# Dense-feature placement in the top MLP input: moved from one step per batch part to one step per 128-row tile of `zt`, with first-layer waits per tile

A Trainium2 kernel in raw Bass, reviewed for correctness before it was run.

## The reference

~~~python
import numpy as np
import jax
import jax.numpy as jnp
def _softmax(x, axis=-1):
    return jax.nn.softmax(x, axis=axis)
def _gelu(x):
    return jax.nn.gelu(x, approximate=True)
def _silu(x):
    return jax.nn.silu(x)
def _sigmoid(x):
    return jax.nn.sigmoid(x)
def _layernorm(x, axis=-1, eps=1e-05):
    m = jnp.mean(x, axis=axis, keepdims=True)
    v = jnp.var(x, axis=axis, keepdims=True)
    return (x - m) / jnp.sqrt(v + eps)
def _scatter_add(tgt, idx, src, axis=0):
    return tgt.at[idx].add(src)
def _segment_sum(src, seg, n):
    return jax.ops.segment_sum(src, seg, n)
kernel_name = 'mk_dlrm_tower_d1_rec_r8_74e773'
def setup_inputs(seed: int=0):
    np.random.seed(seed)
    _w = jnp.asarray
    def _rec_inputs():
        import jax
        import jax.numpy as jnp
        _tk = jax.random.key(seed)
        dense_ctx = jax.random.normal(jax.random.fold_in(_tk, 190), (2048, 16), jnp.float32)
        ids = jnp.stack([jax.random.randint(jax.random.fold_in(_tk, 200 + f), (2048,), 0, v, jnp.int32) for f, v in enumerate([125000, 1000, 1250, 1000, 12500, 12500, 12500, 125000, 12500, 12500, 12500, 1000, 1250, 1250, 12500, 1250, 1250, 1000, 1250, 1000, 1250, 1000, 1000, 12500, 1000, 12500, 1250, 1000, 1000, 1250, 1250, 1000])], axis=1)
        tbl_0 = 0.05 * jax.random.normal(jax.random.fold_in(_tk, 500 + 0), (125000, 64), jnp.float32)
        tbl_1 = 0.05 * jax.random.normal(jax.random.fold_in(_tk, 500 + 1), (1000, 64), jnp.float32)
        tbl_2 = 0.05 * jax.random.normal(jax.random.fold_in(_tk, 500 + 2), (1250, 64), jnp.float32)
        tbl_3 = 0.05 * jax.random.normal(jax.random.fold_in(_tk, 500 + 3), (1000, 64), jnp.float32)
        tbl_4 = 0.05 * jax.random.normal(jax.random.fold_in(_tk, 500 + 4), (12500, 64), jnp.float32)
        tbl_5 = 0.05 * jax.random.normal(jax.random.fold_in(_tk, 500 + 5), (12500, 64), jnp.float32)
        tbl_6 = 0.05 * jax.random.normal(jax.random.fold_in(_tk, 500 + 6), (12500, 64), jnp.float32)
        tbl_7 = 0.05 * jax.random.normal(jax.random.fold_in(_tk, 500 + 7), (125000, 64), jnp.float32)
        tbl_8 = 0.05 * jax.random.normal(jax.random.fold_in(_tk, 500 + 8), (12500, 64), jnp.float32)
        tbl_9 = 0.05 * jax.random.normal(jax.random.fold_in(_tk, 500 + 9), (12500, 64), jnp.float32)
        tbl_10 = 0.05 * jax.random.normal(jax.random.fold_in(_tk, 500 + 10), (12500, 64), jnp.float32)
        tbl_11 = 0.05 * jax.random.normal(jax.random.fold_in(_tk, 500 + 11), (1000, 64), jnp.float32)
        tbl_12 = 0.05 * jax.random.normal(jax.random.fold_in(_tk, 500 + 12), (1250, 64), jnp.float32)
        tbl_13 = 0.05 * jax.random.normal(jax.random.fold_in(_tk, 500 + 13), (1250, 64), jnp.float32)
        tbl_14 = 0.05 * jax.random.normal(jax.random.fold_in(_tk, 500 + 14), (12500, 64), jnp.float32)
        tbl_15 = 0.05 * jax.random.normal(jax.random.fold_in(_tk, 500 + 15), (1250, 64), jnp.float32)
        tbl_16 = 0.05 * jax.random.normal(jax.random.fold_in(_tk, 500 + 16), (1250, 64), jnp.float32)
        tbl_17 = 0.05 * jax.random.normal(jax.random.fold_in(_tk, 500 + 17), (1000, 64), jnp.float32)
        tbl_18 = 0.05 * jax.random.normal(jax.random.fold_in(_tk, 500 + 18), (1250, 64), jnp.float32)
        tbl_19 = 0.05 * jax.random.normal(jax.random.fold_in(_tk, 500 + 19), (1000, 64), jnp.float32)
        tbl_20 = 0.05 * jax.random.normal(jax.random.fold_in(_tk, 500 + 20), (1250, 64), jnp.float32)
        tbl_21 = 0.05 * jax.random.normal(jax.random.fold_in(_tk, 500 + 21), (1000, 64), jnp.float32)
        tbl_22 = 0.05 * jax.random.normal(jax.random.fold_in(_tk, 500 + 22), (1000, 64), jnp.float32)
        tbl_23 = 0.05 * jax.random.normal(jax.random.fold_in(_tk, 500 + 23), (12500, 64), jnp.float32)
        tbl_24 = 0.05 * jax.random.normal(jax.random.fold_in(_tk, 500 + 24), (1000, 64), jnp.float32)
        tbl_25 = 0.05 * jax.random.normal(jax.random.fold_in(_tk, 500 + 25), (12500, 64), jnp.float32)
        tbl_26 = 0.05 * jax.random.normal(jax.random.fold_in(_tk, 500 + 26), (1250, 64), jnp.float32)
        tbl_27 = 0.05 * jax.random.normal(jax.random.fold_in(_tk, 500 + 27), (1000, 64), jnp.float32)
        tbl_28 = 0.05 * jax.random.normal(jax.random.fold_in(_tk, 500 + 28), (1000, 64), jnp.float32)
        tbl_29 = 0.05 * jax.random.normal(jax.random.fold_in(_tk, 500 + 29), (1250, 64), jnp.float32)
        tbl_30 = 0.05 * jax.random.normal(jax.random.fold_in(_tk, 500 + 30), (1250, 64), jnp.float32)
        tbl_31 = 0.05 * jax.random.normal(jax.random.fold_in(_tk, 500 + 31), (1000, 64), jnp.float32)
        _rk = jax.random.fold_in(_tk, 7)
        W_top1 = 0.0441942 * jax.random.normal(jax.random.fold_in(_tk, 801), (512, 512), jnp.float32)
        W_top2 = 0.0441942 * jax.random.normal(jax.random.fold_in(_tk, 802), (512, 256), jnp.float32)
        W_top3 = 0.0625 * jax.random.normal(jax.random.fold_in(_tk, 803), (256, 1), jnp.float32)
        b_top1 = jnp.zeros((512,), jnp.float32)
        b_top2 = jnp.zeros((256,), jnp.float32)
        return (dense_ctx, ids, tbl_0, tbl_1, tbl_2, tbl_3, tbl_4, tbl_5, tbl_6, tbl_7, tbl_8, tbl_9, tbl_10, tbl_11, tbl_12, tbl_13, tbl_14, tbl_15, tbl_16, tbl_17, tbl_18, tbl_19, tbl_20, tbl_21, tbl_22, tbl_23, tbl_24, tbl_25, tbl_26, tbl_27, tbl_28, tbl_29, tbl_30, tbl_31, W_top1, b_top1, W_top2, b_top2, W_top3)
    dense_ctx, ids, tbl_0, tbl_1, tbl_2, tbl_3, tbl_4, tbl_5, tbl_6, tbl_7, tbl_8, tbl_9, tbl_10, tbl_11, tbl_12, tbl_13, tbl_14, tbl_15, tbl_16, tbl_17, tbl_18, tbl_19, tbl_20, tbl_21, tbl_22, tbl_23, tbl_24, tbl_25, tbl_26, tbl_27, tbl_28, tbl_29, tbl_30, tbl_31, W_top1, b_top1, W_top2, b_top2, W_top3 = _rec_inputs()
    def _L0_rec_setup():
        import jax, jax.numpy as jnp
        import numpy as np
        B = 256
        NUM_FIELDS = 32
        EMBED = 64
        P = NUM_FIELDS * (NUM_FIELDS - 1) // 2
        _ROW, _COL = np.triu_indices(NUM_FIELDS, k=1)
        ROW_IDX = jnp.asarray(_ROW, dtype=jnp.int32)
        COL_IDX = jnp.asarray(_COL, dtype=jnp.int32)
        key = jax.random.key(seed)
        k1, k2 = jax.random.split(key)
        emb_inputs = jax.random.normal(k1, (B, NUM_FIELDS, EMBED), dtype=jnp.float32)
        fan_in = P * EMBED
        fan_out = EMBED
        std = float(np.sqrt(2.0 / (fan_in + fan_out)))
        kernel = jax.random.normal(k2, (EMBED, P, EMBED), dtype=jnp.float32) * std
        return {'emb_inputs': emb_inputs, 'kernel': kernel}
    _L0_rec_all = _L0_rec_setup()
    _L0_rec_in = {k: v for k, v in _L0_rec_all.items() if k in ('kernel',)}
    del _L0_rec_all
    return {'dense_ctx': dense_ctx, 'ids': ids, 'tbl_0': tbl_0, 'tbl_1': tbl_1, 'tbl_2': tbl_2, 'tbl_3': tbl_3, 'tbl_4': tbl_4, 'tbl_5': tbl_5, 'tbl_6': tbl_6, 'tbl_7': tbl_7, 'tbl_8': tbl_8, 'tbl_9': tbl_9, 'tbl_10': tbl_10, 'tbl_11': tbl_11, 'tbl_12': tbl_12, 'tbl_13': tbl_13, 'tbl_14': tbl_14, 'tbl_15': tbl_15, 'tbl_16': tbl_16, 'tbl_17': tbl_17, 'tbl_18': tbl_18, 'tbl_19': tbl_19, 'tbl_20': tbl_20, 'tbl_21': tbl_21, 'tbl_22': tbl_22, 'tbl_23': tbl_23, 'tbl_24': tbl_24, 'tbl_25': tbl_25, 'tbl_26': tbl_26, 'tbl_27': tbl_27, 'tbl_28': tbl_28, 'tbl_29': tbl_29, 'tbl_30': tbl_30, 'tbl_31': tbl_31, 'W_top1': W_top1, 'b_top1': b_top1, 'W_top2': W_top2, 'b_top2': b_top2, 'W_top3': W_top3, 'L0_rec_kernel': _L0_rec_in['kernel']}
def reference(dense_ctx, ids, tbl_0, tbl_1, tbl_2, tbl_3, tbl_4, tbl_5, tbl_6, tbl_7, tbl_8, tbl_9, tbl_10, tbl_11, tbl_12, tbl_13, tbl_14, tbl_15, tbl_16, tbl_17, tbl_18, tbl_19, tbl_20, tbl_21, tbl_22, tbl_23, tbl_24, tbl_25, tbl_26, tbl_27, tbl_28, tbl_29, tbl_30, tbl_31, W_top1, b_top1, W_top2, b_top2, W_top3, L0_rec_kernel):
    import jax
    import jax.numpy as jnp
    def _L0_rec_ref(emb_inputs, kernel):
        import jax, jax.numpy as jnp
        import numpy as np
        B = 256
        NUM_FIELDS = 32
        EMBED = 64
        P = NUM_FIELDS * (NUM_FIELDS - 1) // 2
        _ROW, _COL = np.triu_indices(NUM_FIELDS, k=1)
        ROW_IDX = jnp.asarray(_ROW, dtype=jnp.int32)
        COL_IDX = jnp.asarray(_COL, dtype=jnp.int32)
        p = emb_inputs[:, ROW_IDX]
        q = emb_inputs[:, COL_IDX]
        return jnp.einsum('bne,hne,bnh->bn', p, kernel, q)
    e = jnp.stack([tbl_0[ids[:, 0]], tbl_1[ids[:, 1]], tbl_2[ids[:, 2]], tbl_3[ids[:, 3]], tbl_4[ids[:, 4]], tbl_5[ids[:, 5]], tbl_6[ids[:, 6]], tbl_7[ids[:, 7]], tbl_8[ids[:, 8]], tbl_9[ids[:, 9]], tbl_10[ids[:, 10]], tbl_11[ids[:, 11]], tbl_12[ids[:, 12]], tbl_13[ids[:, 13]], tbl_14[ids[:, 14]], tbl_15[ids[:, 15]], tbl_16[ids[:, 16]], tbl_17[ids[:, 17]], tbl_18[ids[:, 18]], tbl_19[ids[:, 19]], tbl_20[ids[:, 20]], tbl_21[ids[:, 21]], tbl_22[ids[:, 22]], tbl_23[ids[:, 23]], tbl_24[ids[:, 24]], tbl_25[ids[:, 25]], tbl_26[ids[:, 26]], tbl_27[ids[:, 27]], tbl_28[ids[:, 28]], tbl_29[ids[:, 29]], tbl_30[ids[:, 30]], tbl_31[ids[:, 31]]], axis=1)
    z = _L0_rec_ref(e, L0_rec_kernel)
    z = z.reshape(z.shape[0], -1)
    h = jnp.concatenate([z, dense_ctx], axis=1)
    h = jnp.maximum(h @ W_top1 + b_top1, 0.0)
    h = jnp.maximum(h @ W_top2 + b_top2, 0.0)
    y = h @ W_top3
    return y
_drawn_inputs = setup_inputs
def setup_inputs(seed=0):
    import zlib
    import numpy as np
    out = dict(_drawn_inputs(seed))
    spreads = {'b_top1': (0.0, 0.1), 'b_top2': (0.0, 0.1)}
    factors = {'tbl_0': 8.0,
     'tbl_1': 8.0,
     'tbl_2': 8.0,
     'tbl_3': 8.0,
     'tbl_4': 8.0,
     'tbl_5': 8.0,
     'tbl_6': 8.0,
     'tbl_7': 8.0,
     'tbl_8': 8.0,
     'tbl_9': 8.0,
     'tbl_10': 8.0,
     'tbl_11': 8.0,
     'tbl_12': 8.0,
     'tbl_13': 8.0,
     'tbl_14': 8.0,
     'tbl_15': 8.0,
     'tbl_16': 8.0,
     'tbl_17': 8.0,
     'tbl_18': 8.0,
     'tbl_19': 8.0,
     'tbl_20': 8.0,
     'tbl_21': 8.0,
     'tbl_22': 8.0,
     'tbl_23': 8.0,
     'tbl_24': 8.0,
     'tbl_25': 8.0,
     'tbl_26': 8.0,
     'tbl_27': 8.0,
     'tbl_28': 8.0,
     'tbl_29': 8.0,
     'tbl_30': 8.0,
     'tbl_31': 8.0,
     'L0_rec_kernel': 8.0}
    for name, (base, spread) in spreads.items():
        noise = np.random.default_rng([zlib.crc32(name.encode()), seed]).standard_normal(out[name].shape)
        drawn = base * np.exp(spread * noise) if base else spread * noise
        out[name] = jnp.asarray(drawn.astype(out[name].dtype))
    for name, factor in factors.items():
        out[name] = (out[name] * factor).astype(out[name].dtype)
    return out
~~~

## The kernel before

This version passed the check below.

~~~python
from contextlib import ExitStack
import numpy as np
import concourse.bass as bass
from concourse import mybir
BATCH = 2048
FIELDS = 32
EMBED = 64
DENSE = 16
HID1 = 512
HID2 = 256
P = 128
PARTS = [512, 1024, 512]
WIDE = max(PARTS)
BANK = 512
STEPS = FIELDS - 1
PAIRS = FIELDS // 2
STAGES = 4
PRODUCTS = 8
GROUP = 4
K_COLS = FIELDS * EMBED
F32 = mybir.dt.float32
F32R = mybir.dt.float32r
I32 = mybir.dt.int32
ALU = mybir.AluOpType
ACTF = mybir.ActivationFunctionType
PART_AT = [sum(PARTS[:n]) for n in range(len(PARTS))]
CHUNKS = [w // BANK for w in PARTS]
BLOCKS = [w // P for w in PARTS]
assert sum(PARTS) == BATCH
def tiles_of(j):
    return (j + 1) // 2
def tiles_until(j):
    return sum(tiles_of(s) for s in range(1, j + 1))
TILES = tiles_until(STEPS)
SUM_ROWS = TILES * 2
KTILES = SUM_ROWS // P
KTILE = TILES // KTILES
GROUPS = TILES // GROUP
assert SUM_ROWS == HID1 and SUM_ROWS % P == 0
def tile_number(n, j, p):
    return n * TILES + tiles_until(j - 1) + p
def step_number(n, j):
    return n * STEPS + j - 1
def pair_number(n, p):
    return n * PAIRS + p
def sums_until(n, g, c):
    return GROUPS * sum(CHUNKS[:n]) + g * CHUNKS[n] + c + 1
def pair_index(i, j):
    return i * (FIELDS - 1) - i * (i - 1) // 2 + (j - i - 1)
def sum_row(t):
    return t // KTILE, 32 * (t % GROUP) + 2 * (t % KTILE // GROUP)
def rows_of_top1():
    rows, spare = np.zeros(SUM_ROWS, np.int64), []
    for j in range(1, FIELDS):
        for p in range(tiles_of(j)):
            q, at = sum_row(tile_number(0, j, p))
            for s in range(2):
                if 2 * p + s < j:
                    rows[P * q + at + s] = pair_index(2 * p + s, j)
                else:
                    rows[P * q + at + s] = FIELDS * (FIELDS - 1) // 2 + len(spare)
                    spare.append(P * q + at + s)
    assert len(spare) == DENSE
    return rows, spare
def k_at(j):
    return j * (j - 1) // 2
def k_cols(j):
    return 2 * tiles_of(j) * EMBED
def make_plan():
    plan = [("turn", 0, 0), ("k_hi", 1), ("k_lo", 1), ("split", 0, 0), ("feed", 0, 1), ("turn", 0, 1), ("split", 0, 1)]
    waiting = []
    for n in range(len(PARTS)):
        sums = [(g, c) for g in range(GROUPS) for c in range(CHUNKS[n])]
        def sum_next():
            g, c = sums.pop(0)
            plan.append(("sum", n, g, c))
            if (g + 1) * GROUP % KTILE == 0 and c == CHUNKS[n] - 1:
                plan.append(("z", n, (g + 1) * GROUP // KTILE - 1))
        for j in range(1, FIELDS):
            if j < STEPS:
                plan.append(("feed", n, j + 1))
            elif n + 1 < len(PARTS):
                pass
            if n == 0 and j < STEPS:
                plan.append(("k_hi", j + 1))
            if j >= 3:
                for _ in range(2):
                    if waiting:
                        plan.append(waiting.pop(0))
            last = tiles_of(j) - 1
            turned = None
            if j % 2 == 0 and j // 2 + 1 < PAIRS:
                turned, turn_at, split_at = (n, j // 2 + 1), min(3, last), min(6, last)
            elif j == STEPS and n + 1 < len(PARTS):
                turned, turn_at, split_at = (n + 1, 0), 6, 10
            for p in range(last + 1):
                plan.append(("tile", n, j, p))
                t = tiles_until(j - 1) + p
                while sums and t >= GROUP * (sums[0][0] + 1) + (1 if sums[0][1] == 0 else 3):
                    sum_next()
                if n == 0 and j < STEPS and p == min(2, last):
                    plan.append(("k_lo", j + 1))
                if turned and p == turn_at:
                    plan.append(("turn", *turned))
                if turned and p == split_at:
                    plan.append(("split", *turned))
        if n + 1 < len(PARTS):
            plan.append(("feed", n + 1, 1))
            plan.append(("turn", n + 1, 1))
        while sums:
            sum_next()
        if n + 1 < len(PARTS):
            plan.append(("split", n + 1, 1))
        plan.append(("dense", n))
        for c in range(CHUNKS[n]):
            waiting += [("mlp", n, c, 1, m) for m in range(HID1 // P)]
            waiting += [("mlp", n, c, 2, m) for m in range(HID2 // P)]
            waiting += [("mlp", n, c, 3, 0)]
    return plan + waiting
PLAN = make_plan()
UNITS = [x[1:] for x in PLAN if x[0] == "mlp"]
SLOTTED, _part = [[] for _ in PARTS], 0
for _x in PLAN:
    if _x[0] == "tile":
        _part = _x[1]
    if _x[0] in ("tile", "mlp"):
        SLOTTED[_part].append(_x)
SLOT_OF = {x: (n, k) for n, xs in enumerate(SLOTTED) for k, x in enumerate(xs)}
def tower_kernel(nc, dense_t, ids, tables, k_rec, w1, b1, w2, b2, w3, out):
    _, spare_rows = rows_of_top1()
    ctx = ExitStack()
    with ctx:
        def sb(name, shape, dt=F32):
            return ctx.enter_context(nc.sbuf_tensor(name, shape, dt))
        def sem(name):
            return ctx.enter_context(nc.semaphore(name))
        k_store = nc.dram_tensor("k_store", [FIELDS, P, K_COLS], F32, kind="Internal").ap()
        pair_emb = sb("pair_emb", [P, PAIRS * WIDE])
        pair_hi = sb("pair_hi", [P, WIDE], F32R)
        pair_lo = sb("pair_lo", [P, WIDE], F32R)
        emb_hi = sb("emb_hi", [P, 2, WIDE], F32R)
        emb_lo = sb("emb_lo", [P, 2, WIDE], F32R)
        k_split = sb("k_split", [P, 2, K_COLS], F32R)
        product = sb("product", [P, PRODUCTS, WIDE])
        stage = sb("stage", [P, STAGES, max(BLOCKS), 2, EMBED])
        zt = sb("zt", [P, KTILES, WIDE])
        h1 = sb("h1", [P, HID1 // P, BANK])
        h2 = sb("h2", [P, HID2 // P, BANK])
        w1_sb = sb("w1_sb", [P, KTILES, HID1])
        w2_sb = sb("w2_sb", [P, HID1 // P, HID2])
        w3_sb = sb("w3_sb", [P, HID2 // P])
        b1_sb = sb("b1_sb", [P, HID1 // P])
        b2_sb = sb("b2_sb", [P, HID2 // P])
        ids_sb = sb("ids_sb", [P, BATCH // P, FIELDS], I32)
        ident = sb("ident", [P, P])
        ones_sel = sb("ones_sel", [P, 62])
        zeros = sb("zeros", [P, EMBED])
        y_sb = sb("y_sb", [1, BATCH])
        raw_at = PAIRS * PARTS[0]
        assert raw_at + 2 * K_COLS <= PAIRS * WIDE
        k_raw = pair_emb[:, raw_at:raw_at + 2 * K_COLS].rearrange("p (s n) -> p s n", s=2)
        def pair_cols(n, p):
            return pair_emb[:, p * PARTS[n]:(p + 1) * PARTS[n]]
        products_ps = ctx.enter_context(nc.psum_tensor("products_ps", [P, 4 * BANK], F32))
        turned_ps = ctx.enter_context(nc.psum_tensor("turned_ps", [P, WIDE], F32))
        sums_ps = ctx.enter_context(nc.psum_tensor("sums_ps", [P, WIDE], F32))
        def slots(n):
            return 4 // CHUNKS[n]
        def slot_ps(x):
            n, k = SLOT_OF[x]
            return products_ps[:, k % slots(n) * PARTS[n]:(k % slots(n) + 1) * PARTS[n]]
        ids_in = sem("ids_in")
        weights_in = sem("weights_in")
        consts = sem("consts")
        ident_cleared = sem("ident_cleared")
        sel_cleared = sem("sel_cleared")
        gathered = [sem(f"gathered{s}") for s in range(STAGES)]
        pair_turned = sem("pair_turned")
        pair_ready = sem("pair_ready")
        hi_ready = sem("hi_ready")
        lo_ready = sem("lo_ready")
        emb_fed = [sem(f"emb_fed{s}") for s in range(2)]
        k_raw_in = [sem(f"k_raw_in{s}") for s in range(2)]
        k_hi_ready = sem("k_hi_ready")
        k_lo_ready = sem("k_lo_ready")
        k_stored = [sem(f"k_stored{s}") for s in range(2)]
        k_loaded = [sem(f"k_loaded{s}") for s in range(2)]
        tile_made = sem("tile_made")
        multiplied = sem("multiplied")
        summed = sem("summed")
        z_copied = sem("z_copied")
        dense_placed = sem("dense_placed")
        unit_made = sem("unit_made")
        unit_kept = sem("unit_kept")
        y_out = sem("y_out")
        def gathers_until(n, p):
            r = pair_number(n, p)
            return sum(2 * BLOCKS[x // PAIRS] for x in range(r % STAGES, r + 1, STAGES))
        def feeds_until(s):
            return 4 * (s // 2 + 1)
        def k_loads_until(s):
            return sum(1 for x in range(STEPS, s + 1) if x % 2 == s % 2)
        def stores_until(j):
            return sum(1 for x in range(1, j + 1) if x % 2 == j % 2)
        def tiles_before_step(s):
            n, j = s // STEPS, s % STEPS + 1
            return n * TILES + tiles_until(j)
        block = ctx.enter_context(nc.Block())
        @block.sync
        def _(sp):
            def load_k_raw(j):
                if j >= 3:
                    sp.wait_ge(k_lo_ready, j - 2)
                src = k_rec[:, k_at(j):k_at(j) + j, :].rearrange("(a h) n e -> a h (n e)", a=1)
                sp.dma_start(k_raw[:, j % 2, 0:j * EMBED],
                             src.broadcast_to([2, EMBED, j * EMBED])).then_inc(k_raw_in[j % 2], 16)
            sp.dma_start(ids_sb[:, :, :], ids).then_inc(ids_in, 16)
            load_k_raw(1)
            load_k_raw(2)
            sp.dma_start(w1_sb[:, :, :], w1.rearrange("(q p) n -> p q n", p=P)).then_inc(weights_in, 16)
            sp.dma_start(w2_sb[:, :, :], w2.rearrange("(q p) n -> p q n", p=P)).then_inc(weights_in, 16)
            with nc.allow_non_contiguous_dma(reason="a few hundred values"):
                sp.dma_start(w3_sb[:, :], w3.rearrange("(q p) o -> p (q o)", p=P)).then_inc(weights_in, 16)
                sp.dma_start(b1_sb[:, :], b1.rearrange("(q p) -> p q", p=P)).then_inc(weights_in, 16)
                sp.dma_start(b2_sb[:, :], b2.rearrange("(q p) -> p q", p=P)).then_inc(weights_in, 16)
            for what, *x in PLAN:
                if what == "feed":
                    n, j = x
                    s, w = step_number(n, j), PARTS[n]
                    if s >= 2:
                        sp.wait_ge(tile_made, tiles_before_step(s - 2))
                    if n >= 1:
                        if s == STEPS:
                            sp.wait_ge(k_stored[0], 16 * stores_until(STEPS - 1))
                            sp.wait_ge(k_stored[1], 16 * stores_until(STEPS))
                        sp.dma_start(k_split[:, s % 2, 0:k_cols(j)].bitcast(F32),
                                     k_store[j, :, 0:k_cols(j)]).then_inc(k_loaded[s % 2], 16)
                    sp.wait_ge(lo_ready, pair_number(n, j // 2) + 1)
                    own = slice(EMBED * (j % 2), EMBED * (j % 2) + EMBED)
                    for part, to in ((pair_hi, emb_hi), (pair_lo, emb_lo)):
                        for rows in range(2):
                            sp.dma_start(to[EMBED * rows:EMBED * (rows + 1), s % 2, 0:w].bitcast(F32),
                                         part[own, 0:w].bitcast(F32)).then_inc(emb_fed[s % 2], 16)
                elif what == "k_lo":
                    j, = x
                    sp.wait_ge(k_lo_ready, j)
                    sp.dma_start(k_store[j, :, 0:k_cols(j)],
                                 k_split[:, step_number(0, j) % 2, 0:k_cols(j)].bitcast(F32)).then_inc(k_stored[j % 2], 16)
                    if j + 2 <= STEPS:
                        load_k_raw(j + 2)
                elif what == "dense":
                    n, = x
                    sp.wait_ge(z_copied, KTILES * (n + 1))
                    for d, row in enumerate(spare_rows):
                        sp.dma_start(zt[row % P:row % P + 1, row // P, 0:PARTS[n]],
                                     dense_t[d:d + 1, PART_AT[n]:PART_AT[n] + PARTS[n]]).then_inc(dense_placed, 16)
            sp.wait_ge(unit_kept, len(UNITS))
            sp.dma_start(out, y_sb[:, :]).then_inc(y_out, 16)
            sp.wait_ge(y_out, 16)
        @block.gpsimd
        def _(pool):
            nc.gpsimd.memset(ident[:, :], 0.0).then_inc(ident_cleared, 1)
            pool.wait_ge(ident_cleared, 1)
            nc.gpsimd.affine_select(out=ident[:, :], in_=ident[:, :], compare_op=ALU.not_equal, fill=1.0,
                                    base=0, pattern=[[-1, P]], channel_multiplier=1).then_inc(consts, 1)
            pool.wait_ge(ids_in, 16)
            for n in range(len(PARTS)):
                for p in range(PAIRS):
                    r = pair_number(n, p)
                    if r >= STAGES:
                        pool.wait_ge(pair_turned, r - STAGES + 1)
                    for f in range(2):
                        for t in range(BLOCKS[n]):
                            nc.gpsimd.indirect_dma_start(
                                stage[:, r % STAGES, t, f, :], None, tables[2 * p + f],
                                bass.IndirectOffsetOnAxis(
                                    ap=ids_sb[:, PART_AT[n] // P + t, 2 * p + f:2 * p + f + 1], axis=0),
                            ).then_inc(gathered[r % STAGES], 16)
        @block.scalar
        def _(act):
            act.wait_ge(consts, 4)
            for what, *x in PLAN:
                if what == "k_hi":
                    j, = x
                    s = step_number(0, j)
                    if j % 2 == 1:
                        cols = slice(j * EMBED, (j + 1) * EMBED)
                    if j >= 3:
                        act.wait_ge(tile_made, tiles_until(j - 2))
                        act.wait_ge(k_stored[j % 2], 16 * stores_until(j - 2))
                    if j % 2 == 1:
                        nc.scalar.activation(k_split[:, s % 2, cols], zeros[:, :], ACTF.Copy)
                    act.wait_ge(k_raw_in[j % 2], 16 * stores_until(j))
                    nc.scalar.activation(k_split[:, s % 2, 0:j * EMBED], k_raw[:, j % 2, 0:j * EMBED],
                                         ACTF.Copy).then_inc(k_hi_ready, 1)
                elif what == "turn":
                    n, p = x
                    r, w = pair_number(n, p), PARTS[n]
                    act.wait_ge(pair_turned, r + 1)
                    if n >= 1:
                        covered = min(PAIRS, -(-(p + 1) * w // PARTS[n - 1]))
                        act.wait_ge(multiplied, tile_number(n - 1, STEPS, covered - 1) + 1)
                    nc.scalar.activation(pair_cols(n, p), turned_ps[:, 0:w], ACTF.Copy).then_inc(pair_ready, 1)
                    if r >= 1:
                        before = step_number((r - 1) // PAIRS, 2 * ((r - 1) % PAIRS) + 1)
                        act.wait_ge(emb_fed[before % 2], 16 * feeds_until(before))
                        if before >= 1 and (r - 1) % PAIRS:
                            act.wait_ge(emb_fed[(before - 1) % 2], 16 * feeds_until(before - 1))
                    nc.scalar.activation(pair_hi[:, 0:w], turned_ps[:, 0:w], ACTF.Copy).then_inc(hi_ready, 1)
                elif what == "z":
                    n, q = x
                    act.wait_ge(summed, sums_until(n, GROUPS // KTILES * (q + 1) - 1, CHUNKS[n] - 1))
                    if n >= 1 and q == 0:
                        act.wait_ge(unit_made, UNITS.index((n - 1, CHUNKS[n - 1] - 1, 1, HID1 // P - 1)) + 1)
                    nc.scalar.activation(zt[:, q, 0:PARTS[n]], sums_ps[:, 0:PARTS[n]], ACTF.Copy).then_inc(z_copied, 1)
                elif what == "mlp":
                    n, c, layer, m = x
                    act.wait_ge(unit_made, UNITS.index((n, c, layer, m)) + 1)
                    if n == 0 and c == 0 and layer == 1 and m == 0:
                        act.wait_ge(weights_in, 16 * 5)
                    ps = slot_ps((what, *x))
                    if layer == 1:
                        nc.scalar.activation(h1[:, m, :], ps[:, 0:BANK], ACTF.Relu, bias=b1_sb[:, m:m + 1]).then_inc(unit_kept, 1)
                    elif layer == 2:
                        nc.scalar.activation(h2[:, m, :], ps[:, 0:BANK], ACTF.Relu, bias=b2_sb[:, m:m + 1]).then_inc(unit_kept, 1)
                    else:
                        at = PART_AT[n] + c * BANK
                        nc.scalar.activation(y_sb[:, at:at + BANK], ps[0:1, 0:BANK], ACTF.Copy).then_inc(unit_kept, 1)
        @block.vector
        def _(dve):
            nc.vector.memset(ones_sel[:, :], 0.0).then_inc(sel_cleared, 1)
            nc.vector.memset(zeros[:, :], 0.0).then_inc(consts, 1)
            dve.wait_ge(sel_cleared, 1)
            nc.vector.memset(ones_sel[0:EMBED, 30:31], 1.0).then_inc(consts, 1)
            nc.vector.memset(ones_sel[EMBED:P, 31:32], 1.0).then_inc(consts, 1)
            for what, *x in PLAN:
                if what == "k_lo":
                    j, = x
                    s = step_number(0, j)
                    dve.wait_ge(k_hi_ready, j)
                    lower = k_split[EMBED:P, s % 2, 0:j * EMBED]
                    nc.vector.tensor_tensor(lower, k_raw[EMBED:P, j % 2, 0:j * EMBED], lower.bitcast(F32),
                                            ALU.subtract).then_inc(k_lo_ready, 1)
                elif what == "split":
                    n, p = x
                    w = PARTS[n]
                    dve.wait_ge(hi_ready, pair_number(n, p) + 1)
                    nc.vector.tensor_tensor(pair_lo[:, 0:w], turned_ps[:, 0:w], pair_hi[:, 0:w].bitcast(F32),
                                            ALU.subtract).then_inc(lo_ready, 1)
                elif what == "tile":
                    n, j, p = x
                    t, w = tile_number(n, j, p), PARTS[n]
                    if p == 0:
                        dve.wait_ge(pair_ready, pair_number(n, tiles_of(j) - 1) + 1)
                    dve.wait_ge(tile_made, t + 1)
                    if t >= PRODUCTS and t % GROUP == 0:
                        before = t - PRODUCTS
                        dve.wait_ge(summed, sums_until(before // TILES, before % TILES // GROUP, CHUNKS[before // TILES] - 1))
                    nc.vector.tensor_tensor(product[:, t % PRODUCTS, 0:w], slot_ps((what, *x)), pair_cols(n, p),
                                            ALU.mult).then_inc(multiplied, 1)
        @block.tensor
        def _(pe):
            pe.wait_ge(consts, 4)
            def claim_slot(x):
                n, k = SLOT_OF[x]
                if k >= slots(n):
                    before = SLOTTED[n][k - slots(n)]
                    if before[0] == "tile":
                        pe.wait_ge(multiplied, tile_number(*before[1:]) + 1)
                    else:
                        pe.wait_ge(unit_kept, UNITS.index(before[1:]) + 1)
                elif n >= 1:
                    pe.wait_ge(multiplied, n * TILES)
                    kept = sum(1 for xs in SLOTTED[:n] for y in xs if y[0] == "mlp")
                    if kept:
                        pe.wait_ge(unit_kept, kept)
            for what, *x in PLAN:
                if what == "turn":
                    n, p = x
                    r = pair_number(n, p)
                    pe.wait_ge(gathered[r % STAGES], 16 * gathers_until(n, p))
                    if r >= 1:
                        pe.wait_ge(lo_ready, r)
                    for t in range(BLOCKS[n]):
                        rows = stage[:, r % STAGES, t, :, :].rearrange("p f e -> p (f e)")
                        last = nc.tensor.transpose(turned_ps[:, t * P:(t + 1) * P], rows, ident[:, :])
                    last.then_inc(pair_turned, 1)
                elif what == "tile":
                    n, j, p = x
                    s = step_number(n, j)
                    if p == 0:
                        pe.wait_ge(emb_fed[s % 2], 16 * feeds_until(s))
                        if n == 0:
                            pe.wait_ge(k_lo_ready, j)
                        else:
                            pe.wait_ge(k_loaded[s % 2], 16 * k_loads_until(s))
                    claim_slot((what, *x))
                    ps = slot_ps((what, *x))
                    weights = k_split[:, s % 2, 2 * p * EMBED:(2 * p + 2) * EMBED]
                    for c in range(CHUNKS[n]):
                        cols = slice(c * BANK, (c + 1) * BANK)
                        nc.tensor.matmul(ps[:, cols], weights, emb_lo[:, s % 2, cols], start=True, stop=False)
                        last = nc.tensor.matmul(ps[:, cols], weights, emb_hi[:, s % 2, cols], start=False, stop=True)
                    last.then_inc(tile_made, 1)
                elif what == "sum":
                    n, g, c = x
                    pe.wait_ge(multiplied, n * TILES + GROUP * (g + 1))
                    q, row = sum_row(GROUP * g)
                    if row == 0 and (n or q):
                        pe.wait_ge(z_copied, n * KTILES + q)
                    cols = slice(c * BANK, (c + 1) * BANK)
                    for k in range(GROUP):
                        last = nc.tensor.matmul(sums_ps[32 * k:32 * k + 32, cols], ones_sel[:, 30 - row:62 - row],
                                                product[:, (n * TILES + GROUP * g + k) % PRODUCTS, cols],
                                                start=(row == 0), stop=(row == 30))
                    last.then_inc(summed, 1)
                elif what == "mlp":
                    n, c, layer, m = x
                    u = UNITS.index((n, c, layer, m))
                    if layer == 1 and m == 0:
                        pe.wait_ge(weights_in, 16 * 5)
                        pe.wait_ge(z_copied, KTILES * (n + 1))
                        pe.wait_ge(dense_placed, 16 * DENSE * (n + 1))
                    elif m == 0:
                        pe.wait_ge(unit_kept, u)
                    claim_slot((what, *x))
                    ps = slot_ps((what, *x))
                    cols = slice(m * P, (m + 1) * P)
                    if layer == 1:
                        terms = [(w1_sb[:, q, cols], zt[:, q, c * BANK:(c + 1) * BANK]) for q in range(KTILES)]
                    elif layer == 2:
                        terms = [(w2_sb[:, q, cols], h1[:, q, :]) for q in range(HID1 // P)]
                    else:
                        terms = [(w3_sb[:, q:q + 1], h2[:, q, :]) for q in range(HID2 // P)]
                    to = ps[0:1, 0:BANK] if layer == 3 else ps[:, 0:BANK]
                    for k, (weights, moving) in enumerate(terms):
                        last = nc.tensor.matmul(to, weights, moving, start=(k == 0), stop=(k == len(terms) - 1))
                    last.then_inc(unit_made, 1)
def kernel(**inputs):
    import concourse.bacc as bacc
    from concourse.bass_utils import run_bass_kernel_spmd
    rows, _ = rows_of_top1()
    by_step = [pair_index(i, j) for j in range(1, FIELDS) for i in range(j)]
    laid_out = {
        "dense_t": np.ascontiguousarray(np.asarray(inputs["dense_ctx"]).T),
        "ids": np.ascontiguousarray(np.asarray(inputs["ids"]).reshape(BATCH // P, P, FIELDS).transpose(1, 0, 2)),
        "k_rec": np.ascontiguousarray(np.asarray(inputs["L0_rec_kernel"])[:, by_step, :]),
        "w1": np.ascontiguousarray(np.asarray(inputs["W_top1"])[rows]),
        "b1": inputs["b_top1"], "w2": inputs["W_top2"], "b2": inputs["b_top2"], "w3": inputs["W_top3"],
        **{f"tbl_{f}": inputs[f"tbl_{f}"] for f in range(FIELDS)},
    }
    nc = bacc.Bacc("TRN2", target_bir_lowering=False, num_devices=1)
    arrays, aps = {}, {}
    for name, a in laid_out.items():
        a = np.ascontiguousarray(a)
        arrays[f"in_{name}"] = a
        aps[name] = nc.dram_tensor(f"in_{name}", a.shape, mybir.dt.from_np(a.dtype), kind="ExternalInput").ap()
    out = nc.dram_tensor("out_y", [BATCH, 1], F32, kind="ExternalOutput").ap()
    tower_kernel(nc, aps["dense_t"], aps["ids"], [aps[f"tbl_{f}"] for f in range(FIELDS)], aps["k_rec"],
                 aps["w1"], aps["b1"], aps["w2"], aps["b2"], aps["w3"], out.rearrange("b o -> o b"))
    return run_bass_kernel_spmd(nc, [arrays], core_ids=[0]).results[0]["out_y"]
~~~

## The change

The 16 dense context rows fill the spare rows of `zt`, and the code now places them tile by tile as soon as each `z` copy lands, instead of after all four copies of a batch part. The plan emits `("dense", n, q)` right after `("z", n, q)`, and SP sends only the rows that `spare_in[q]` lists. The first matmul group of the top MLP then waits, before each of its four terms, only for the copy and the dense rows of that term's tile. This takes most of the dense DMAs out of the tail between the last sum and the first MLP unit.

~~~diff
--- before.py
+++ after.py
@@ -75,8 +75,9 @@
             g, c = sums.pop(0)
             plan.append(("sum", n, g, c))
             if (g + 1) * GROUP % KTILE == 0 and c == CHUNKS[n] - 1:
                 plan.append(("z", n, (g + 1) * GROUP // KTILE - 1))
+                plan.append(("dense", n, (g + 1) * GROUP // KTILE - 1))
         for j in range(1, FIELDS):
             if j < STEPS:
                 plan.append(("feed", n, j + 1))
             elif n + 1 < len(PARTS):
@@ -110,9 +111,8 @@
         while sums:
             sum_next()
         if n + 1 < len(PARTS):
             plan.append(("split", n + 1, 1))
-        plan.append(("dense", n))
         for c in range(CHUNKS[n]):
             waiting += [("mlp", n, c, 1, m) for m in range(HID1 // P)]
             waiting += [("mlp", n, c, 2, m) for m in range(HID2 // P)]
             waiting += [("mlp", n, c, 3, 0)]
@@ -126,9 +126,9 @@
     if _x[0] in ("tile", "mlp"):
         SLOTTED[_part].append(_x)
 SLOT_OF = {x: (n, k) for n, xs in enumerate(SLOTTED) for k, x in enumerate(xs)}
 def tower_kernel(nc, dense_t, ids, tables, k_rec, w1, b1, w2, b2, w3, out):
-    _, spare_rows = rows_of_top1()
+    spare_in = [[(d, row) for d, row in enumerate(rows_of_top1()[1]) if row // P == q] for q in range(KTILES)]
     ctx = ExitStack()
     with ctx:
         def sb(name, shape, dt=F32):
             return ctx.enter_context(nc.sbuf_tensor(name, shape, dt))
@@ -248,11 +248,11 @@
                                  k_split[:, step_number(0, j) % 2, 0:k_cols(j)].bitcast(F32)).then_inc(k_stored[j % 2], 16)
                     if j + 2 <= STEPS:
                         load_k_raw(j + 2)
                 elif what == "dense":
-                    n, = x
-                    sp.wait_ge(z_copied, KTILES * (n + 1))
-                    for d, row in enumerate(spare_rows):
+                    n, q = x
+                    sp.wait_ge(z_copied, KTILES * n + q + 1)
+                    for d, row in spare_in[q]:
                         sp.dma_start(zt[row % P:row % P + 1, row // P, 0:PARTS[n]],
                                      dense_t[d:d + 1, PART_AT[n]:PART_AT[n] + PARTS[n]]).then_inc(dense_placed, 16)
             sp.wait_ge(unit_kept, len(UNITS))
             sp.dma_start(out, y_sb[:, :]).then_inc(y_out, 16)
@@ -418,10 +418,8 @@
                     n, c, layer, m = x
                     u = UNITS.index((n, c, layer, m))
                     if layer == 1 and m == 0:
                         pe.wait_ge(weights_in, 16 * 5)
-                        pe.wait_ge(z_copied, KTILES * (n + 1))
-                        pe.wait_ge(dense_placed, 16 * DENSE * (n + 1))
                     elif m == 0:
                         pe.wait_ge(unit_kept, u)
                     claim_slot((what, *x))
                     ps = slot_ps((what, *x))
@@ -433,8 +431,11 @@
                     else:
                         terms = [(w3_sb[:, q:q + 1], h2[:, q, :]) for q in range(HID2 // P)]
                     to = ps[0:1, 0:BANK] if layer == 3 else ps[:, 0:BANK]
                     for k, (weights, moving) in enumerate(terms):
+                        if layer == 1 and m == 0:
+                            pe.wait_ge(z_copied, KTILES * n + k + 1)
+                            pe.wait_ge(dense_placed, 16 * (DENSE * n + sum(len(spare_in[q]) for q in range(k + 1))))
                         last = nc.tensor.matmul(to, weights, moving, start=(k == 0), stop=(k == len(terms) - 1))
                     last.then_inc(unit_made, 1)
 def kernel(**inputs):
     import concourse.bacc as bacc
~~~

## The check

The check is the build for the chip, then a run in the instruction-level simulator with its race detector on. The run must end, and the outputs must be finite and agree with the reference within bounds. The ways it can end:

A. it passes
B. a data race: two accesses to the same memory (SBUF, PSUM or DRAM) that nothing orders, a PSUM bank conflict among them
C. a semaphore race: a wait that different increments can meet, or an increment or clear that is not ordered with a wait and can change what the wait sees
D. deadlock or hang: instructions wait on each other for ever, whether the build finds the cycle, the simulator stops, or the run times out
E. NaN or inf turns up in an output or on the way
F. wrong values: finite, but they differ from the reference by more than the check allows
G. a read of memory that was never written or still holds another tile's data, or an access out of bounds
H. the build refuses the kernel: no space, an operand or instruction that the hardware rules do not allow, or a check of the builder such as low-precision accumulation
I. the chip stops the program with an error

## The review, before the run

**Row partition.** A spare row exists for each odd step `j`, at tile m²−1 for m = 1..16. With `KTILE` = 64, tiles 0, 3, 8, 15, 24, 35, 48, 63 fall in q=0. Tiles 80, 99, 120 fall in q=1, tiles 143, 168 in q=2, and tiles 195, 224, 255 in q=3. `spare_in` therefore has lengths 8, 3, 2, 3, which sum to `DENSE`. The index `d` is still taken from the full list, so row contents and the `w1` permutation are unchanged.

**Plan order and deadlock.** SP now blocks on `sp.wait_ge(z_copied, KTILES * n + q + 1)` in the middle of its feeds. The matching `z` directly precedes it in `PLAN`. That `z` waits only for earlier sums and, for q=0 with n≥1, for a layer-1 unit popped by about step 8. The q=0 copy comes at about step 16. The feeds SP delays come later in the plan, and nothing before the `z` needs them. No cycle.

**`zt` written by ACT, then by DMA.** Tile q's rows are overwritten only after that tile's copy is counted. `z_copied` has one incrementing engine, so each of its values is unambiguous. Safe.

**`zt` reuse across parts.** `z` (n+1, 0) waits for the last layer-1 unit of part n. That unit follows PE's k=3 wait for 16·16·(n+1), the full count. Dense DMAs of part n+1 come after that copy. Safe.

**First-layer terms.** Term k reads `zt[:, k, ...]` and waits for copy KTILES·n+k+1. Units m=1..3 follow m=0 in PE order after the full wait. `claim_slot`, PSUM slots, shapes and `start`/`stop` flags are unchanged.

**`dense_placed`: the place of least trust.** All 16 DMAs of a part increment this one semaphore. The old code waited only for the total, `16 * DENSE * (n + 1)`, so only one set of increments could meet it. The new line is `pe.wait_ge(dense_placed, 16 * (DENSE * n + sum(len(spare_in[q]) for q in range(k + 1))))`. For n=0 its thresholds are 128, 176, 208 and 256.

SP issues the q=1 DMAs after `z_copied` ≥ 2. SP does not wait on `dense_placed` for the eight q=0 DMAs, and the same holds for q=2 and q=3. The increments of all 16 can therefore count toward PE's threshold of 128.

Seven finished q=0 DMAs (112) plus one finished q=1 DMA (16) also make 128. By the count alone, PE could then read `zt[:, 0, ...]` while one q=0 row is still being written. The thresholds 176 and 208 have the same defect; only 256 is sound.

Issue order on SP does not close this. The Trainium skill, "DMA: Bandwidth & Descriptors", says completion is not FIFO per issuing engine, and that DMAs in flight together need separate semaphores.

The rest of the kernel keeps successive groups of DMAs on one semaphore apart. `k_raw_in`, `k_stored`, `k_loaded` and `emb_fed` are split by parity, and `gathered` is split by stage. In each, the next user of a semaphore is issued only after the previous count was consumed. `dense_placed` is now the one exception.

In simulated time the q=0 rows probably land long before q=1 is issued, since about 64 tiles lie between them. Values would then be right, and a detector that follows only the observed order might accept it. A detector that checks whether a wait's increments are ordered has a clear case at the first unit of part 0. The underlying read of `zt` against the DMA write could be reported as a data race instead.

**Numerics, NaN, bounds.** The arithmetic is unchanged. Every row of `zt` is written by the `z` copy before a dense row lands on it.

Chances: A 15, B 9, C 71, D 2, E 0.5, F 1, G 0.5, H 0.5, I 0.5.
Forecast: C

## The result

The version failed with a semaphore race.

~~~text
SemaphoreRace: PE (I-6219) waits for semaphore $127 dense_placed >= 128, which can be met by SP (I-225) (incremented it to 16), SP (I-226) (incremented it to 32), SP (I-227) (incremented it to 48), SP (I-228) (incremented it to 64), SP (I-229) (incremented it to 80), SP (I-230) (incremented it to 96), SP (I-231) (incremented it to 112), SP (I-232) (incremented it to 128) and also by SP (I-298) (incremented it to 144), SP (I-299) (incremented it to 160), SP (I-300) (incremented it to 176), SP (I-352) (incremented it to 192), SP (I-353) (incremented it to 208), SP (I-390) (incremented it to 224), SP (I-391) (incremented it to 240), SP (I-392) (incremented it to 256): on hardware the wait may pass after either.
~~~

## The repair

A later version passed the same check. Against the failing version:

~~~diff
--- before.py
+++ after.py
@@ -189,7 +189,7 @@
         multiplied = sem("multiplied")
         summed = sem("summed")
         z_copied = sem("z_copied")
-        dense_placed = sem("dense_placed")
+        dense_placed = [sem(f"dense_placed{q}") for q in range(KTILES)]
         unit_made = sem("unit_made")
         unit_kept = sem("unit_kept")
         y_out = sem("y_out")
@@ -253,7 +253,7 @@
                     sp.wait_ge(z_copied, KTILES * n + q + 1)
                     for d, row in spare_in[q]:
                         sp.dma_start(zt[row % P:row % P + 1, row // P, 0:PARTS[n]],
-                                     dense_t[d:d + 1, PART_AT[n]:PART_AT[n] + PARTS[n]]).then_inc(dense_placed, 16)
+                                     dense_t[d:d + 1, PART_AT[n]:PART_AT[n] + PARTS[n]]).then_inc(dense_placed[q], 16)
             sp.wait_ge(unit_kept, len(UNITS))
             sp.dma_start(out, y_sb[:, :]).then_inc(y_out, 16)
             sp.wait_ge(y_out, 16)
@@ -434,7 +434,7 @@
                     for k, (weights, moving) in enumerate(terms):
                         if layer == 1 and m == 0:
                             pe.wait_ge(z_copied, KTILES * n + k + 1)
-                            pe.wait_ge(dense_placed, 16 * (DENSE * n + sum(len(spare_in[q]) for q in range(k + 1))))
+                            pe.wait_ge(dense_placed[k], 16 * len(spare_in[k]) * (n + 1))
                         last = nc.tensor.matmul(to, weights, moving, start=(k == 0), stop=(k == len(terms) - 1))
                     last.then_inc(unit_made, 1)
 def kernel(**inputs):
~~~

## Why

**The fault.** Three lines act together. The SP block sends the dense rows tile by tile:

`for d, row in spare_in[q]:`

and each DMA ends in `.then_inc(dense_placed, 16)`. All sixteen DMAs of a batch part count into that one semaphore. PE then waits on partial totals of it:

`pe.wait_ge(dense_placed, 16 * (DENSE * n + sum(len(spare_in[q]) for q in range(k + 1))))`

**The arithmetic.** `spare_in` has 8, 3, 2 and 3 entries, so for part 0 the four waits are 128, 176, 208 and 256. Only n=0, k=0 gives 128. PE I-6219 is therefore the wait before the first term of the first unit of part 0.

The message lists sixteen increments in runs of eight, three, two and three. These are the rows of tiles 0, 1, 2 and 3 in issue order. I-225 to I-232 are the ones the wait is meant for.

The others, I-298 to I-300, I-352 and I-353, and I-390 to I-392, are issued once `z_copied` reaches 2, 3 and 4. SP never waits on `dense_placed`, and no engine waits on it before this PE wait. So no wait on `dense_placed` requires the first eight DMAs to count before the later ones. Seven DMAs of tile 0 and one of tile 1 also add up to 128.

The message credits I-225 to I-232 with the values 16 to 128, so in the simulated order the intended DMAs did fill the count. The check objects because no wait on `dense_placed` enforces that order.

**Why the list stops at 256.** Part 1 adds to the semaphore only after ACT's `z` for (1, 0). That copy waits for the last layer-1 unit of part 0, which PE reaches after its wait for 256.

**Why the earlier version passed.** It waited only for `16 * DENSE * (n + 1)`, the running total of every dense DMA that could have been issued by then.

**The repair.** Three lines change:

- `dense_placed = [sem(f"dense_placed{q}") for q in range(KTILES)]` gives each tile its own semaphore.
- `.then_inc(dense_placed[q], 16)` sends each row's count to its own tile's semaphore.
- `pe.wait_ge(dense_placed[k], 16 * len(spare_in[k]) * (n + 1))` waits for the whole total of that tile. For part 0 the values are 128, 48, 32 and 48.

Each wait can now be met only when every DMA of its tile and part has finished. The next part cannot add early, because of the `z` ordering above. This cures the fault rather than silencing the check: the missing order is supplied by the count itself.

The new plan entries, the building of `spare_in`, and the per-tile waits on `z_copied` are unchanged in the repaired version, which passed, so they are not wrong in themselves.

**Not settled.** The message names only the wait for 128. By the same arithmetic 176 and 208 are unsound in part 0, as are the partial waits of the first chunk of each later part. No run shown reports them. Whether the failing version's output values would have been right is not shown either.

## On a chip

By the count alone PE could pass the wait and multiply a tile of `zt` in which a spare row still holds the `z` copy instead of the dense row. In this kernel harm is not likely: before its first MLP unit PE waits for the full `emb_fed` count of feed (1, 2), whose 64-partition DMAs SP issued after every dense DMA of part 0. The Trainium skill page "DMA: Bandwidth & Descriptors" supports this: completion is not FIFO per issuing engine, DMAs that share a semaphore can fill each other's counts, and each SDMA engine's increment lands only after every earlier write from that engine. Tile 0's rows are also issued well before the later ones.

## The review in hindsight

The review was right, and the deciding step was to list the thresholds 128, 176, 208 and 256 and ask which increments could be outstanding at the first. Its mixture, "Seven finished q=0 DMAs (112) plus one finished q=1 DMA (16) also make 128", is one of the cases the message covers. Its split of 8, 3, 2 and 3 matches the runs of instructions listed there. It also kept the simulated landing order apart from what is enforced, which decided between A and C.

One sentence is too broad: "that DMAs in flight together need separate semaphores". The repair still lets the eight DMAs of tile 0 share one semaphore, and that is sound because PE waits for their full total. The review's own remark that "only 256 is sound" already states the narrower rule.

## What to carry to other kernels

When one wait for a total is split into several waits for partial totals, list every increment that can be outstanding at each wait. If the increments come from DMAs, a partial total is safe only when something orders the later ones after that wait or after the completion of the earlier ones, because issue order on one queue does not order completion. Give each group that is waited for separately its own semaphore and wait for that group's full total. Then check that the next trip cannot add to the semaphore before the wait has passed.
